# A change to a kernel

A Trainium2 kernel in raw Bass. Each change is traced through the code before it is run; then its result is given, and at the end why.

## The inputs

From the reference program:

~~~python
kernel_name = 'mk_recurrent_d2_jaxref_r8_4292d5'
~~~

The reference program's inputs, by name, type and shape:

~~~text
L0_attn_q: float32 [8, 512, 128]
L0_attn_W_query: float32 [16, 128, 8]
L0_attn_W_key: float32 [16, 128, 8]
L0_attn_W_val: float32 [16, 128, 8]
L0_attn_W_out: float32 [16, 8, 128]
L0_ffn_norm_w: float32 [128]
L0_ffn_w_macro: float32 [4, 128]
L0_ffn_w_micro: float32 [4, 2, 128]
L0_ffn_w1: float32 [8, 256, 128]
L0_ffn_w2: float32 [8, 128, 256]
L1_attn_random_phases: float32 [128]
L1_attn_W_mag: float32 [128, 128]
L1_attn_b_mag: float32 [128]
L1_attn_W_q: float32 [128, 128]
L1_attn_b_q: float32 [128]
L1_attn_ln_g: float32 [512]
L1_attn_ln_b: float32 [512]
L1_attn_W1: float32 [256, 512]
L1_attn_b1: float32 [256]
L1_attn_W2: float32 [128, 256]
L1_attn_b2: float32 [128]
L1_ffn_router_w: float32 [8, 128]
L1_ffn_w1: float32 [128, 1024]
L1_ffn_w2: float32 [1024, 128]
~~~

## The kernel

This version passes the check below. Parts that the changes do not touch are left out, as marked.

~~~python
from contextlib import ExitStack
import numpy as np
import concourse.bass as bass
from concourse import mybir
F32 = mybir.dt.float32
F32R = mybir.dt.float32r
BF16 = mybir.dt.bfloat16
ALU = mybir.AluOpType
ACT = mybir.ActivationFunctionType
AX = mybir.AxisListType
P = 128
B, S, D = 8, 512, 128
NT = S // P
H, HD = 16, 8
HJ = H // 2
PIECES = 3
# ... lines 17 to 22 left out
E0, F0 = 8, 256
C0 = E0 * F0 // P
LOOPS = 2
GROUPS = 4
E1 = 8
G1 = 2 * D
CTX = 4
# ... lines 30 to 33 left out
MAG = 2.5
# ... lines 35 to 43 left out
def build(nc, x, first, second, w1, w2, v1, v2, rows, out):
    ctx = ExitStack()
    with ctx:
# ... lines 47 to 52 left out
        def f_(name):
            return c_first[:, columns(FIRST, name)]
        def g_(name):
            return c_second[:, columns(SECOND, name)]
        ident, wq, wk, wv, wr = f_("ident"), f_("wq"), f_("wk"), f_("wv"), f_("wr")
        lower = f_("lower")
        wo, w_mag, w_q, wr1 = g_("wo"), g_("w_mag"), g_("w_q"), g_("wr1")
# ... lines 60 to 63 left out
        w2_sb, v2_sb = sb("w2_sb", [P, C0, D]), sb("v2_sb", [P, E1, D])
        rows_sb = sb("rows_sb", [1, G1 + D])
        ident_b = sb("ident_b", [P, P], BF16)
        ones = sb("ones", [P, P])
        ones_row = sb("ones_row", [P, S])
        mean_col = sb("mean_col", [P, 1])
        half_pi = sb("half_pi", [P, 1])
        tiny = sb("tiny", [P, 1])
        b_mag_half = sb("b_mag_half", [P, 1])
        minus_half = sb("minus_half", [P, NT])
        euler = sb("euler", [P, NT * E1])
        phi, cos_phi, sin_phi = sb("phi", [P, S]), sb("cos_phi", [P, S]), sb("sin_phi", [P, S])
        w1g = sb("w1g", [P, CTX, G1 + 1])
        b1_all, b2_all = sb("b1_all", [P, G1]), sb("b2_all", [P, D])
        x_next, xin = sb("x_next", [P, NT, D]), sb("xin", [P, NT, D])
        z = sb("z", [P, NT, D])
        zs = sb("zs", [P, NT, D])
        bn6, mv, rstd = sb("bn6", [P, NT, 6]), sb("mv", [P, NT, 2]), sb("rstd", [P, NT])
        bn6_n, mv_n, rstd_n = sb("bn6_n", [P, NT, 6]), sb("mv_n", [P, NT, 2]), sb("rstd_n", [P, NT])
        ssq = sb("ssq", [P, NT])
        xT = sb("xT", [P, S])
        nT = sb("nT", [P, S])
        x_hi, x_lo = sb("x_hi", [P, S], F32R), sb("x_lo", [P, S], F32R)
        parts = sb("parts", [P, 2, PIECES, S], BF16)
        rest = sb("rest", [P, 2, S])
        q_st, k_st = sb("q_st", [P, 2, HJ, S], BF16), sb("k_st", [P, HJ, S], BF16)
        v_aug = sb("v_aug", [P, NT * H, 32])
        hid = sb("hid", [P, C0, S])
        part_y = sb("part_y", [P, 2, NT, D])
        smax = sb("smax", [P, NT, H])
        mrest = sb("mrest", [P, NT, HJ])
        mp = sb("mp", [P, NT, PIECES * HJ], BF16)
        mpt = sb("mpt", [PIECES * HJ, S], BF16)
        probs = sb("probs", [P, 2, 4, S])
        o_sb = sb("o_sb", [P, S])
        oden = sb("oden", [P, NT * 4, 1])
        on = sb("on", [P, NT, 4, 32])
        hT = sb("hT", [P, S])
        gate = sb("gate", [P, NT, D])
# ... lines 103 to 111 left out
        cw = sb("cw", [P, NT, E0])
        wsum = sb("wsum", [P, NT])
        gw, first_wins = sb("gw", [P, NT, GROUPS]), sb("first_wins", [P, NT, GROUPS])
        tg, wgt, turns, phq = (probs[:, 0, n, :] for n in range(4))
        ph_abs, cq, sq, wc = (probs[:, 1, n, :] for n in range(4))
        ga = probs[:, 0, 0:2, :].rearrange("p a (t g) -> p (a t) g", t=2)
        gT = probs[:, 0, 2:4, :]
        mem = sb("mem", [P, 2, S])
        mem_r, mem_i = mem[:, 0, :], mem[:, 1, :]
        ctxt, squares = hid[:, 8:12, :], hid[:, 12:15, :]
        ws, acc, inv = sb("ws", [P, S]), sb("acc", [P, S]), sb("inv", [P, S])
# ... lines 123 to 125 left out
        scr = [nc.dram_tensor(f"scr_{n}", [PIECES, 2, HD * HJ, S], BF16).ap() for n in "qk"]
        scr_m = nc.dram_tensor("scr_m", [2, PIECES * HJ, S], BF16).ap()
        zeros = nc.dram_tensor("zeros", [PIECES, HJ, S], BF16).ap()
        ps_s = psum("ps_s", [P, 4, S])
        ps_u = psum("ps_u", [P, 2, S])
        ps_y = psum("ps_y", [P, S])
# ... lines 132 to 137 stand in the diff
        w_in = sem("w_in")
        x_in, stored, zeroed = sem("x_in"), sem("stored"), sem("zeroed")
        set_up = sem("set_up")
        set_pool, set_pe, set_act = sem("set_pool"), sem("set_pe"), sem("set_act")
        met = sem("met")
        go = {n: sem(f"go_{n}") for n in ("pe", "act", "dve", "pool")}
        body = {}
# ... lines 145 to 152 stand in the diff
            body[name] = sem(name)
# ... lines 154 to 159 stand in the diff
        after = {}
        for n in range(UNITS):
            r_ = n % ROUND_UNITS
            at = (n // ROUND_UNITS, (5, 7, 12)[r_] if r_ < 3 else 15 + (r_ - 3) * 5 // 4)
# ... lines 164 to 166 left out
        def _(e):
            def stack(in_body):
                for which in range(2):
                    e.wait_ge(w.parts_ok, which + 1)
                    e.dma_start(scr[which].rearrange("a h r n -> (h r) a n"), parts[:, which, :, :]
                                ).then_inc(w.scr_out, 16)
                if in_body:
                    e.wait_ge(w.s2_ps, 2 * 4 * NT)
                e.wait_ge(w.scr_out, 32)
                for which in range(2):
                    for half in range(2):
                        dst = k_st if which else q_st[:, half]
                        for pattern in (STACK_K if which else STACK_Q):
                            row, first_part, step, n = pattern
                            src = scr[which][first_part:first_part + 1 + step * (n - 1), half]
                            src = src.rearrange("c (k j) n -> k c (j n)", j=HJ)
                            if n > 1 and step == 0:
                                src = src.to_broadcast([HD, n, HJ * S])
# ... lines 185 to 187 left out
                for half in range(2):
                    e.dma_start(q_st[64 * half + ROWS:64 * half + ROWS + PIECES, half], zeros
                                ).then_inc(w.stack_in, 16)
            def shift(r):
                e.wait_ge(w.mpt_ok, r + 1)
                e.dma_start(scr_m[r], mpt[:, :]).then_inc(w.m_out, 16)
                e.wait_ge(w.m_out, 16 * (r + 1))
                src = scr_m[r].rearrange("(p g h a) n -> p g h a n", g=2, h=2, a=2)
                for half in range(2):
                    at = 64 * half + ROWS
                    for g in range(2):
                        e.dma_start(q_st[at:at + PIECES, half, 4 * r + 2 * g:4 * r + 2 * g + 2, :], src[:, g, half]
                                    ).then_inc(w.shift_ok, 16)
# ... lines 201 to 208 left out
            e.dma_start(hid[:, 0:4, :], w1.rearrange("p (a n) -> p a n", a=4)).then_inc(w_in, 16)
            e.dma_start(c_second[:, :], second).then_inc(second_in, 16)
            e.dma_start(rows_sb[:, :], rows).then_inc(second_in, 16)
            e.dma_start(hid[:, 4:6, :], v1.rearrange("p (a n) -> p a n", a=2)).then_inc(w_in, 16)
            e.wait_ge(set_pool, 1)
            e.dma_start(zeros, q_st[64:64 + PIECES, 0]).then_inc(zeroed, 16)
            e.wait_ge(zeroed, 16)
            stack(False)
            e.dma_start(w2_sb[:, :, :], w2.rearrange("p (c d) -> p c d", c=C0)).then_inc(v_in, 16)
            e.dma_start(v2_sb[:, :, :], v2.rearrange("p (c d) -> p c d", c=E1)).then_inc(v_in, 16)
# ... lines 219 to 239 left out
        def _(e):
            def transposed(src, dst, idt, done):
                for t in range(NT):
                    i = e.transpose(dst(t), src(t), idt)
                i.then_inc(done, 1)
            def next_T(in_body):
                e.wait_ge(w.nz_ok, 1)
# ... lines 247 to 255 stand in the diff
                    i = e.matmul(ps_s[:, 2, t * P:(t + 1) * P], nT[:, t * P:(t + 1) * P], wv, start=True, stop=True)
                i.then_inc(w.qkv_ps, 1)
            def unit(n):
                if n >= 2:
                    e.wait_ge(w.max_ok, n - 1)
                half, j = ORDER[n // 2] // HJ, ORDER[n // 2] % HJ
                for a in range(2):
                    t = 2 * (n % 2) + a
                    i = e.matmul(ps_s[:, t, :], q_st[:, half, j, t * P:(t + 1) * P], k_st[:, j, :],
                                 start=True, stop=True)
                i.then_inc(w.s1_ps, 1)
            def shift_rows(r):
                e.wait_ge(w.mp_ok, r + 1)
                e.wait_ge(w.h_ok, C0 * (r + 1))
                transposed(lambda t: mp[:, t, :], lambda t: ps_u16[0:PIECES * HJ, t * P:(t + 1) * P],
                           ident_b[:, :], w.mpt_ps)
            def second_product(bank, n, ex, t, weights, per):
                for c in range(per):
# ... lines 274 to 284 stand in the diff
                i = e.matmul(ps_y[:, 0:G1], ones[:, :], w1g[:, c, 0:G1], start=c == 0, stop=c == CTX - 1)
            for c in range(CTX):
                e.matmul(ps_m[:, 0:G1], hid[:, 8, c * P:(c + 1) * P], w1m[:, c, :], start=c == 0, stop=False)
            e.matmul(ps_m[:, 0:G1], ones[0:1, :], rows_sb[:, 0:G1], start=False, stop=True)
            i = e.matmul(ps_m[:, G1:G1 + D], ones[0:1, :], rows_sb[:, G1:G1 + D], start=True, stop=True)
            i.then_inc(set_act, 1)
            e.wait_ge(v_in, 32)
# ... lines 292 to 300 stand in the diff
                                     start=True, stop=True)
                    i.then_inc(w.lg_ps, 1)
                    e.wait_ge(w.hi_ok, loop + 1)
                    for i_ in range(C0):
                        n = C0 * loop + i_
                        if n >= 2:
                            e.wait_ge(w.h_ok, n - 1)
                        if loop and i_ == 0:
                            e.wait_ge(w.mpt_ok, 1)
                        u, cols = ps_u[:, i_ % 2, :], slice(i_ * P, (i_ + 1) * P)
# ... lines 311 to 314 left out
                        e.matmul(u, w1_hi[:, cols], x_lo[:, :], start=False, stop=True).then_inc(w.u_ps, 1)
                        for m in after.get((loop, i_), ()):
                            unit(m)
                    for ex in range(E0):
                        e.wait_ge(w.h_ok, C0 * loop + 2 * ex + 2)
# ... lines 320 to 328 stand in the diff
                    if loop == 0:
                        shift_rows(0)
                def heads(g):
                    return [(0, 2 * g), (0, 2 * g + 1), (1, 2 * g), (1, 2 * g + 1)]
                def scores(v, pair):
                    g, kt = v // NT, v % NT
                    if v == 0:
                        e.wait_ge(w.max_ok, UNITS - 1 + pair)
                        e.wait_ge(w.shift_ok, 64)
                    else:
                        e.wait_ge(w.p_ok, 2 * (v - 1) + pair + 1)
                    if g == 2 and kt == 0:
                        e.wait_ge(w.shift_ok, 128)
                    for a in range(2):
                        half, j = heads(g)[2 * pair + a]
                        i = e.matmul(ps_s[:, 2 * pair + a, :], k_st[:, j, kt * P:(kt + 1) * P], q_st[:, half, j, :],
                                     start=True, stop=True)
                    i.then_inc(w.s2_ps, 1)
                def values(v):
                    g, kt = v // NT, v % NT
                    e.wait_ge(w.p_ok, 2 * v + 2)
# ... lines 350 to 355 stand in the diff
                        i = e.matmul(ps_u[32 * a:32 * a + 32, g % 2, :], v_aug[:, kt * H + HJ * half + j, :],
                                     probs[:, v % 2, a, :], start=kt == 0, stop=kt == NT - 1,
                                     tile_position=(0, 32 * a))
                    i.then_inc(w.pv_ps, 1)
                def back(g):
                    e.wait_ge(w.o_ok, g + 1)
# ... lines 362 to 368 stand in the diff
                scores(0, 1)
                shift_rows(1)
                for v in range(4 * NT):
                    if v + 1 < 4 * NT:
                        scores(v + 1, 0)
                        scores(v + 1, 1)
# ... lines 375 to 381 stand in the diff
                e.wait_ge(w.hT_ok, 1)
# ... lines 383 to 390 stand in the diff
                e.wait_ge(w.xT_ok, LOOPS + 1)
                e.wait_ge(w.o_ok, 4)
                for t in range(NT):
# ... lines 394 to 401 stand in the diff
                for i_ in range(E1):
                    if i_ == 2:
                        e.wait_ge(w.v_ok, 1)
                    if i_ >= 4:
                        e.wait_ge(w.r_ok, i_ - 3)
                    u, cols = ps_s[:, i_ % 4, :], slice(i_ * P, (i_ + 1) * P)
                    e.matmul(u, v1_hi[:, cols], x_hi[:, :], start=True, stop=False)
                    e.matmul(u, v1_lo[:, cols], x_hi[:, :], start=False, stop=False)
                    if i_ == 0:
# ... lines 411 to 437 stand in the diff
                e.wait_ge(w.tg_ok, 1)
                e.wait_ge(w.ph_ok, 1)
                for t in range(NT):
                    e.wait_ge(w.ge_ok, t + 1)
                    for c in range(2):
                        i = e.transpose(ps_u[:, c, t * P:(t + 1) * P], ga[:, t, c * P:(c + 1) * P], ident)
# ... lines 444 to 447 left out
                for t in range(NT):
                    for c in range(2):
                        i = e.matmul(ps_u[:, 0, t * P:(t + 1) * P], gT[:, c, t * P:(t + 1) * P], w2m[:, c, :],
                                     start=c == 0, stop=c == 1)
                i.then_inc(w.mlp_ps, 1)
                second_of(7)
                meet(e, "pe")
# ... lines 455 to 463 stand in the diff
            def next_second():
                for which in range(2):
# ... lines 466 to 475 stand in the diff
            a(sin_phi[:, :], ws[:, :], ACT.Sin)
            a(cos_phi[:, :], ph_abs, ACT.Sin, bias=half_pi[:, :], scale=-1.0)
            e.wait_ge(set_act, 1)
            e.copy(b1_all[:, :], ps_m[:, 0:G1])
            e.copy(b2_all[:, :], ps_m[:, G1:G1 + D])
            meet(e, "act")
            with e.Fori(0, B):
                for loop in range(LOOPS):
                    e.wait_ge(w.zT_ps, loop + 1)
                    a(xT[:, :], ps_m[:, :], ACT.Copy, scale=f_("norm_w")).then_inc(w.xT_ok, 1)
                    for i in range(C0):
                        if i == 4:
                            e.wait_ge(w.lt_in, loop + 1)
                            a(lt[:, :, :], ld[:, :, :], ACT.Tanh, scale=0.5).then_inc(w.lt_ok, 1)
# ... lines 490 to 507 stand in the diff
                    for pair in range(2):
# ... lines 509 to 544 stand in the diff
                        e.wait_ge(w.za_ok, base if ex < 3 else n - 2)
                    weighted(LOOPS, ex, part_y[:, n % 2] if ex else gate)
                    if ex == 3:
# ... lines 548 to 550 left out
                    if ex == 5:
                        e.wait_ge(w.gT_ps, 1)
                        e.copy(gT[:, :, :], ps_u[:, :, :]).then_inc(w.gT_ok, 1)
                e.wait_ge(w.sum_ok, 1)
                a(gate[:, :, :], gate[:, :, :], ACT.Silu).then_inc(w.gate_ok, 1)
                meet(e, "act")
        @block.gpsimd
        def _(e):
            count = [0]
            def link(ins):
                count[0] += 1
                ins.then_inc(w.pool, 1)
                e.wait_ge(w.pool, count[0])
            def power(dst, src, scale, eps, done):
                link(e.tensor_scalar(dst, src, scale, eps, ALU.mult, ALU.add))
# ... lines 566 to 575 left out
            with e.Fori(0, B):
                count[0] = 0
                e.tensor_copy(xin[:, :, :], x_next[:, :, :]).then_inc(w.x_used, 1)
                def accumulate(n, ex, dst, last_in):
                    e.wait_ge(w.yc_ok, n + 1)
                    link_in = e.tensor_tensor(dst[:, :, :], dst[:, :, :], part_y[:, n % 2], ALU.add)
                    link_in.then_inc(w.za_ok, 1)
                for loop in range(LOOPS):
# ... lines 584 to 595 stand in the diff
                e.wait_ge(w.xT_ok, LOOPS + 1)
                e.tensor_tensor(ctxt[:, 0, :], xT[:, :], cos_phi[:, :], ALU.mult).then_inc(w.c01_ok, 1)
                e.wait_ge(w.sg_in, 1)
# ... lines 599 to 611 stand in the diff
                        e.wait_ge(w.var_ok, 1)
                        power(rstd[:, :], var[:, :], 1.0, 1e-5, w.rstd_ok)
                    e.wait_ge(w.yc_ok, n + 1)
                    if ex > 1:
                        e.wait_ge(w.za_ok, n - 1)
                    e.tensor_tensor(gate[:, :, :], gate[:, :, :], part_y[:, n % 2], ALU.add).then_inc(w.za_ok, 1)
                meet(e, "pool")
        @block.vector
        def _(e):
# ... lines 621 to 625 left out
            tt, ts, stt = e.tensor_tensor, e.tensor_scalar, e.scalar_tensor_tensor
            count = [0]
            def link(ins):
                count[0] += 1
                ins.then_inc(w.dve, 1)
                e.wait_ge(w.dve, count[0])
            def reduce_turns(chain, x_, t_):
                chain(ts(t_, x_, float(1 / (2 * np.pi)), ROUND, ALU.mult, ALU.add))
                chain(ts(t_, t_, ROUND, None, ALU.subtract))
                chain(stt(x_, t_, -TWO_PI_A, x_, ALU.mult, ALU.add))
                chain(stt(x_, t_, -TWO_PI_B, x_, ALU.mult, ALU.add))
            def norm_stats(src, bn, m, done):
                for t in range(NT):
                    i = e.bn_stats(bn[:, t, :], src[:, t, :])
                link(i)
# ... lines 641 to 643 left out
            def norm_apply(src, dst, m, r, done):
                for t in range(NT):
                    i = ts(dst[:, t, :], src[:, t, :], m[:, t, 0:1], r[:, t:t + 1], ALU.subtract, ALU.mult)
                i.then_inc(done, 1)
            def sum_squares(done):
                for t in range(NT):
                    i = e.tensor_tensor_reduce(zs[:, t, :], z[:, t, :], z[:, t, :], 1.0, 0.0, ALU.mult,
                                               ALU.add, ssq[:, t:t + 1])
                i.then_inc(done, 1)
            def rms_apply(r, done):
                for t in range(NT):
                    i = ts(zs[:, t, :], z[:, t, :], r[:, t:t + 1], None, ALU.mult)
                i.then_inc(done, 1)
            def next_norms():
# ... lines 658 to 665 left out
                rms_apply(rstd_n, w.nzs_ok)
            def next_rest():
                for which in range(2):
                    e.wait_ge(w.part_ok, which + 1)
                    tt(rest[:, which, :], ps_s[:, which, :], parts[:, which, 0, :], ALU.subtract
                       ).then_inc(w.rest_ok, 1)
            def next_third():
                for which in range(2):
                    e.wait_ge(w.part_ok, which + 3)
                    tt(parts[:, which, 2, :], rest[:, which, :], parts[:, which, 1, :], ALU.subtract
                       ).then_inc(w.parts_ok, 1)
# ... lines 677 to 703 left out
            e.tensor_scalar(b_mag_half[:, :], f_("b_mag"), 0.5, None, ALU.mult).then_inc(set_pe, 1)
# ... lines 705 to 715 left out
            def split_x(n):
                e.wait_ge(w.xT_ok, n)
                e.tensor_copy(x_hi[:, :], xT[:, :]).then_inc(w.hi_ok, 1)
                e.wait_ge(w.hi_ok, n)
                tt(x_lo[:, :], xT[:, :], x_hi[:, :].bitcast(F32), ALU.subtract).then_inc(w.lo_ok, 1)
            def rank_of(p, n, mask):
# ... lines 722 to 729 left out
                link(tt(b4, b4, t4, ALU.add))
                rk = rank[:, 0:NT * n].rearrange("p (t i) -> p t i", t=NT)
                link(e.tensor_reduce(rk, b4, AX.X, ALU.add))
# ... lines 733 to 737 left out
            def router0_a(loop):
                e.wait_ge(w.lg_ps, loop + 1)
                e.tensor_copy(lg[:, :, :], ps_m[:, 0:NT * 12].rearrange("p (t x) -> p t x", t=NT)
# ... lines 741 to 744 left out
                link(e.tensor_reduce(lm[:, :, 1:5], pair, AX.X, ALU.max))
                tt(ld[:, :, 0:4], lg[:, :, 0:4], lm[:, :, 0:1].to_broadcast([P, NT, 4]), ALU.subtract)
                tt(ld[:, :, 4:12].rearrange("p t (g e) -> p t g e", e=2), pair,
                   lm[:, :, 1:5].unsqueeze(3).to_broadcast([P, NT, 4, 2]), ALU.subtract).then_inc(w.lt_in, 1)
            def router0_ranks(loop):
                pair = lg[:, :, 4:12].rearrange("p t (g e) -> p t g e", e=2)
                e.wait_ge(w.lg_ok, loop + 1)
                tt(first_wins[:, :, :], pair[:, :, :, 0], pair[:, :, :, 1], ALU.is_ge)
                rank_of(lg[:, :, 0:4], 4, low4.unsqueeze(1).to_broadcast([P, NT, 4, 4]))
            def router0_b(loop):
                e.wait_ge(w.lt_ok, loop + 1)
                link(ts(ld[:, :, :], lt[:, :, :], -1.0, 1.0, ALU.mult, ALU.add))
                link(e.reciprocal(ld[:, :, :], ld[:, :, :]))
                link(stt(le[:, :, :].rearrange("p t x -> p (t x)"), lt[:, :, :].rearrange("p t x -> p (t x)"), 1.0,
                         ld[:, :, :].rearrange("p t x -> p (t x)"), ALU.add, ALU.mult))
                pair = le[:, :, 4:12].rearrange("p t (g e) -> p t g e", e=2)
                e.tensor_reduce(lm[:, :, 0:1], le[:, :, 0:4], AX.X, ALU.add)
                e.tensor_reduce(lm[:, :, 1:5], pair, AX.X, ALU.add)
                link(stt(gw[:, :, :], rank[:, 0:NT * 4].rearrange("p (t i) -> p t i", t=NT), 1.5, le[:, :, 0:4],
                         ALU.is_lt, ALU.mult))
                link(e.tensor_reduce(wsum[:, :], gw[:, :, :], AX.X, ALU.add))
                ts(lm[:, :, 1:5], lm[:, :, 1:5], 1e-9, 1.0, ALU.mult, ALU.add)
                link(stt(wsum[:, :], lm[:, :, 0], 1e-9, wsum[:, :], ALU.mult, ALU.add))
                link(tt(lm[:, :, 1:5], lm[:, :, 1:5], bcast(wsum[:, :], 4), ALU.mult))
                link(e.reciprocal(lm[:, :, 1:5], lm[:, :, 1:5]))
                link(tt(gw[:, :, :], gw[:, :, :], lm[:, :, 1:5], ALU.mult))
                cwp = cw[:, :, :].rearrange("p t (g e) -> p t g e", e=2)
                link(tt(cwp[:, :, :, 0], first_wins[:, :, :], gw[:, :, :], ALU.mult))
                tt(cwp[:, :, :, 1], gw[:, :, :], cwp[:, :, :, 0], ALU.subtract).then_inc(w.cw_ok, 1)
            def max_of(n):
                e.wait_ge(w.s1_ps, n + 1)
                t = 2 * (n % 2)
                e.tensor_reduce(smax[:, t:t + 2, n // 2], ps_s[:, t:t + 2, :], AX.X, ALU.max).then_inc(w.max_ok, 1)
            def negated_maxima(r):
                e.wait_ge(w.max_ok, ROUND_UNITS * (r + 1))
                if r:
                    e.wait_ge(w.mpt_ps, r)
                sm = smax[:, :, HJ * r:HJ * (r + 1)]
                link(ts(mp[:, :, 0:HJ], sm, -1.0, None, ALU.mult))
                link(stt(mrest[:, :, :], sm, -1.0, mp[:, :, 0:HJ], ALU.mult, ALU.subtract))
                link(e.tensor_copy(mp[:, :, HJ:2 * HJ], mrest[:, :, :]))
                tt(mp[:, :, 2 * HJ:3 * HJ], mrest[:, :, :], mp[:, :, HJ:2 * HJ], ALU.subtract
                   ).then_inc(w.mp_ok, 1)
            with e.Fori(0, B):
                count[0] = 0
                for loop in range(LOOPS):
                    split_x(loop + 1)
                    router0_a(loop)
                    router0_ranks(loop)
                    first_unit = ROUND_UNITS * loop
                    max_of(first_unit)
# ... lines 796 to 815 stand in the diff
                        e.wait_ge(w.oN_ps, g)
                    e.tensor_copy(o_sb[:, :], ps_u[:, g % 2, :]).then_inc(w.o_ok, 1)
                    e.wait_ge(w.oN_ps, g + 1)
                    src = ps_m[:, :].rearrange("p (a k) -> p a k", k=32)
                    link(e.reciprocal(oden[:, :, :], src[:, :, HD:HD + 1]))
                    dst = on[:, :, g, :].rearrange("p t (a v) -> p t a v", v=HD)
                    tt(dst, ps_m[:, :].rearrange("p (t a k) -> p t a k", t=NT, k=32)[:, :, :, 0:HD],
# ... lines 823 to 833 stand in the diff
                e.wait_ge(w.x1_ok, 1)
                norm_stats(x1, bn6, mv, w.stats_ok)
                next_rest()
                e.wait_ge(w.rstd_ok, 2)
                norm_apply(x1, yn, mv, rstd, w.yn_ok)
                next_v()
                split_x(LOOPS + 1)
# ... lines 841 to 872 stand in the diff
                e.wait_ge(w.sq_ok, 3)
                link(tt(mem_i, mem_i, cq, ALU.mult))
                e.wait_ge(w.rot_in, 2)
                tt(ctxt[:, 2, :], wc, turns, ALU.add).then_inc(w.ri_ok, 1)
                tt(ctxt[:, 3, :], mem_i, ws[:, :], ALU.subtract).then_inc(w.ri_ok, 1)
                e.wait_ge(w.sg_ok, 1)
                link(ts(le[:, :, 0:E1], le[:, :, 0:E1], 1.0, None, ALU.add))
                link(e.reciprocal(lg[:, :, 0:E1], le[:, :, 0:E1]))
                rk = rank_of(lg[:, :, 0:E1], E1, low8.unsqueeze(1).to_broadcast([P, NT, E1, E1]))
                link(stt(cw[:, :, :], rk, 1.5, lg[:, :, 0:E1], ALU.is_lt, ALU.mult))
                link(e.tensor_reduce(wsum[:, :], cw[:, :, :], AX.X, ALU.add))
# ... lines 884 to 889 stand in the diff
                tt(var[:, :], stat[:, :, 1], var[:, :], ALU.subtract).then_inc(w.var_ok, 1)
                e.wait_ge(w.rstd_ok, 3)
                for t in range(NT):
                    stt(ga[:, t, :], ps_s[:, t, 0:G1], rstd[:, t:t + 1], b1_all[:, :], ALU.mult, ALU.add
                        ).then_inc(w.ga_ok, 1)
                e.wait_ge(stored, 16)
                e.nop().then_inc(stored, -16)
# ... lines 897 to 904 stand in the diff
                            gate[:, t, :], ALU.mult, ALU.add)
                i.then_inc(w.sum_ok, 1)
                e.wait_ge(w.gate_ok, 2)
                link(tt(of, of, gf, ALU.mult))
                tt(of, of, x1f, ALU.add).then_inc(w.out_ok, 1)
                meet(e, "dve")
_INPUTS = ("x", "first", "second", "w1", "w2", "v1", "v2", "rows")
def _layouts(i):
    a = {k: np.asarray(v) for k, v in i.items()}
    by_half = lambda v: v.reshape(2, HJ, D, HD).transpose(2, 0, 3, 1).reshape(D, D)
    column = lambda v: v.reshape(-1, P).T
    first = dict(
        ident=np.eye(P, dtype=np.float32),
# ... lines 918 to 920 left out
        wr=np.concatenate([a["L0_ffn_w_macro"], a["L0_ffn_w_micro"].reshape(E0, D)]).T,
# ... lines 922 to 924 left out
        b_q=column(a["L1_attn_b_q"]),
        ln_g=column(a["L1_attn_ln_g"]),
        ln_b=column(a["L1_attn_ln_b"]),
        pos=np.broadcast_to(np.arange(S, dtype=np.float32), (P, S)),
    )
    return a, first, column
def kernel(**inputs):
# ... lines 932 to 938 left out
    second = dict(
        wo=a["L0_attn_W_out"].reshape(2, 4, 2, HD, D).transpose(1, 0, 2, 3, 4).reshape(D, D),
        w_mag=a["L1_attn_W_mag"].T,
        w_q=a["L1_attn_W_q"].T,
        w2m=a["L1_attn_W2"].reshape(D, 2, P).transpose(2, 1, 0).reshape(P, G1),
        wr1=a["L1_ffn_router_w"].T,
        w1m=a["L1_attn_W1"].reshape(G1, CTX, P).transpose(2, 1, 0).reshape(P, CTX * G1),
    )
    arrays = dict(
# ... lines 948 to 950 left out
        w1=a["L0_ffn_w1"].reshape(E0 * F0, D).T,
        w2=a["L0_ffn_w2"].reshape(E0, D, 2, P).transpose(3, 0, 2, 1).reshape(P, C0 * D),
        v1=a["L1_ffn_w1"],
        v2=a["L1_ffn_w2"].reshape(E1, P, D).transpose(1, 0, 2).reshape(P, E1 * D),
# ... lines 955 to 962 left out
    args.append(nc.dram_tensor("out_0", (B, S, D), F32, kind="ExternalOutput").ap())
    build(nc, *args)
    return run(nc, [sent], core_ids=[0]).results[0]["out_0"]
~~~

## The check

Each version is built for the chip and then run in the instruction-level simulator with its race detector on. The run must end, and the outputs must be finite and agree with the reference within bounds. A version can fail by a data race, a semaphore race, a deadlock, NaN or inf, wrong values, a read of memory that it has not written, or a refusal by the build. The simulator fills memory that was never written with NaN and refuses most reads of bytes that still belong to an earlier tile.

## Change 1, to the kernel above

~~~diff
--- before.py
+++ after.py
@@ -132,6 +132,8 @@
         ps_m = psum("ps_m", [P, S])
         ps_u16 = ps_u[:, 0, :].bitcast(BF16)
         y_bank = (ps_y, ps_m)
+        def last_bank(t):
+            return ps_m if t < NT // 2 else ps_u[:, 1, :]
         def sem(name):
             return ctx.enter_context(nc.semaphore(name))
         first_in, second_in, v_in = sem("first_in"), sem("second_in"), sem("v_in")
@@ -145,8 +147,8 @@
         for name in (
             "nstats_ok nrstd_ok nz_ok nssq_ok nzs_ok nzT_ps nT_ok qkv_ps part_ok rest_ok parts_ok v_ok "
             "scr_out stack_in x_used ssq_ok rstd_ok zs_ok z_ok zT_ps xT_ok hi_ok lo_ok lg_ps lg_ok lt_in lt_ok "
-            "cw_ok u_ps h_ok y_ps yc_ok za_ok s1_ps max_ok mp_ok mpt_ps mpt_ok m_out shift_ok s2_ps p_ok "
-            "pv_ps o_ok oN_ps on_ok onT_ps hT_ok att_ps gate_ok x1_ok stats_ok yn_ok ynb_ok mq_ps r_ok tg_ok ph_ok "
+            "cw_ok u_ps h_ok y_ps yc_ok za_ok zc_ok s1_ps max_ok mp_ok mpt_ps mpt_ok m_out shift_ok s2_ps p_ok "
+            "pv_ps o_ok oN_ps on_ok onT_ps hT_ok att_ps gate_ok x1_ok stats_ok yn_ok ynb_ok mq_ps r_ok b_ok tg_ok ph_ok "
             "sc_ok acc_ok inv_in mem_ok f_ps a_ok sg_in sg_ok c01_ok rot_in ri_ok sq_ok g_ps var_ok ga_ok "
             "ge_ok gT_ps gT_ok mlp_ps sum_ok out_ok dve pool"
         ).split():
@@ -154,6 +156,7 @@
         numbers = sorted(int(s.num) for s in body.values())
         assert numbers[-1] - numbers[0] == len(numbers) - 1
         w = type("W", (), body)
+        POOL_SQUARES = range(2, 6)
         UNITS = 2 * H
         ROUND_UNITS = UNITS // 2
         ORDER = [half * HJ + 2 * g + a for g in range(4) for half in range(2) for a in range(2)]
@@ -247,9 +250,10 @@
                 if in_body:
                     e.wait_ge(w.p_ok, 2 * 4 * NT)
                 transposed(lambda t: z[:, t, :], lambda t: ps_s[:, 3, t * P:(t + 1) * P], ident, w.nzT_ps)
-            def next_qk():
+            def next_q():
                 e.wait_ge(w.nT_ok, 1)
                 e.matmul(ps_s[:, 0, :], wq, nT[:, :], start=True, stop=True).then_inc(w.qkv_ps, 1)
+            def next_k():
                 e.matmul(ps_s[:, 1, :], wk, nT[:, :], start=True, stop=True).then_inc(w.qkv_ps, 1)
             def next_v():
                 for t in range(NT):
@@ -274,11 +278,12 @@
                     m = per * ex + c
                     i = e.matmul(bank[:, t * P:(t + 1) * P], hid[:, m, t * P:(t + 1) * P], weights[:, m, :],
                                  start=c == 0, stop=c == per - 1)
-                if t == NT - 1:
+                if t == NT - 1 or (n < LOOPS and ex == E0 - 1 and t == NT // 2 - 1):
                     i.then_inc(w.y_ps, 1)
             e.wait_ge(first_in, 16)
             next_T(False)
-            next_qk()
+            next_q()
+            next_k()
             next_v()
             e.wait_ge(set_pe, 1)
             for c in range(CTX):
@@ -292,9 +297,11 @@
             meet(e, "pe")
             with e.Fori(0, B):
                 for loop in range(LOOPS):
-                    if loop:
-                        e.wait_ge(w.zs_ok, 1)
-                    transposed(lambda t: zs[:, t, :], lambda t: ps_m[:, t * P:(t + 1) * P], ident, w.zT_ps)
+                    for t in range(NT):
+                        if loop:
+                            e.wait_ge(w.zs_ok, t + 1)
+                        i = e.transpose(ps_m[:, t * P:(t + 1) * P], zs[:, t, :], ident)
+                    i.then_inc(w.zT_ps, 1)
                     e.wait_ge(w.xT_ok, loop + 1)
                     for t in range(NT):
                         i = e.matmul(ps_m[:, t * 12:(t + 1) * 12], xT[:, t * P:(t + 1) * P], wr,
@@ -320,9 +327,10 @@
                         if ex == 1:
                             e.wait_ge(w.lg_ok, loop + 1)
                         if ex >= 2:
-                            e.wait_ge(w.yc_ok, (E0 - 1) * loop + ex - 1)
+                            e.wait_ge(w.yc_ok, (E0 - 2) * loop + ex - 1)
                         for t in range(NT):
-                            second_product(y_bank[ex % 2], loop, ex, t, w2_sb, 2)
+                            bank = last_bank(t) if ex == E0 - 1 else y_bank[ex % 2]
+                            second_product(bank, loop, ex, t, w2_sb, 2)
                             if t % 2:
                                 for m in after.get((loop, C0 + 2 * ex + t // 2), ()):
                                     unit(m)
@@ -350,6 +358,8 @@
                     if kt == 0:
                         if g >= 2:
                             e.wait_ge(w.o_ok, g - 1)
+                        elif g == 1:
+                            e.wait_ge(w.z_ok, 2 * NT * LOOPS)
                         else:
                             e.wait_ge(w.mpt_ok, 2)
                     for a, (half, j) in enumerate(heads(g)):
@@ -362,7 +372,7 @@
                     if g:
                         e.wait_ge(w.on_ok, g)
                     else:
-                        e.wait_ge(w.z_ok, LOOPS)
+                        e.wait_ge(w.z_ok, 2 * NT * LOOPS)
                     transposed(lambda t: o_sb[:, t * P:(t + 1) * P], lambda t: ps_m[:, t * P:(t + 1) * P],
                                ident, w.oN_ps)
                 scores(0, 0)
@@ -375,7 +385,9 @@
                     values(v)
                     if v % NT == 1 and v > NT:
                         back(v // NT - 1)
+                next_T(True)
                 back(3)
+                next_q()
                 e.wait_ge(w.on_ok, 4)
                 transposed(lambda t: on[:, t, :, :].rearrange("p g k -> p (g k)"),
                            lambda t: ps_m[:, t * P:(t + 1) * P], ident, w.onT_ps)
@@ -383,8 +395,7 @@
                 for t in range(NT):
                     i = e.matmul(ps_y[:, t * P:(t + 1) * P], hT[:, t * P:(t + 1) * P], wo, start=True, stop=True)
                 i.then_inc(w.att_ps, 1)
-                next_T(True)
-                next_qk()
+                next_k()
                 next_v()
                 e.wait_ge(w.yn_ok, 1)
                 transposed(lambda t: yn[:, t, :], lambda t: ps_m[:, t * P:(t + 1) * P], ident, w.zT_ps)
@@ -394,8 +405,8 @@
                     i = e.matmul(ps_m[:, t * E1:(t + 1) * E1], xT[:, t * P:(t + 1) * P], wr1,
                                  start=True, stop=True)
                 i.then_inc(w.lg_ps, 1)
-                e.matmul(ps_u[:, 0, :], w_q, xT[:, :], start=True, stop=True).then_inc(w.mq_ps, 1)
-                e.matmul(ps_u[:, 1, :], w_mag, xT[:, :], start=True, stop=True).then_inc(w.mq_ps, 1)
+                e.matmul(ps_u[:, 0, :], w_mag, xT[:, :], start=True, stop=True).then_inc(w.mq_ps, 1)
+                e.matmul(ps_u[:, 1, :], w_q, xT[:, :], start=True, stop=True).then_inc(w.mq_ps, 1)
                 e.wait_ge(w.hi_ok, LOOPS + 1)
                 e.wait_ge(w.rest_ok, 2)
                 e.wait_ge(w.part_ok, 2)
@@ -411,27 +422,35 @@
                         e.wait_ge(w.lo_ok, LOOPS + 1)
                     e.matmul(u, v1_hi[:, cols], x_lo[:, :], start=False, stop=True).then_inc(w.f_ps, 1)
                 def second_of(ex):
-                    e.wait_ge(w.a_ok, ex + 1)
+                    if ex in POOL_SQUARES:
+                        e.wait_ge(w.b_ok, ex - POOL_SQUARES[0] + 1)
+                    else:
+                        e.wait_ge(w.a_ok, ex + 1 if ex < POOL_SQUARES[0] else ex + 1 - len(POOL_SQUARES))
                     if ex == 0:
                         e.wait_ge(w.x1_ok, 1)
                     if ex == 1:
                         e.wait_ge(w.sg_in, 1)
                     if ex >= 2:
-                        e.wait_ge(w.yc_ok, (E0 - 1) * LOOPS + ex - 1)
+                        e.wait_ge(w.yc_ok, (E0 - 2) * LOOPS + ex - 1)
                     for t in range(NT):
                         second_product(y_bank[ex % 2], LOOPS, ex, t, v2_sb, 1)
                 second_of(0)
                 second_of(1)
+                e.wait_ge(w.r_ok, E1)
+                e.wait_ge(w.c01_ok, 2)
+                for t in range(NT):
+                    for c in range(2):
+                        e.matmul(ps_s[:, t, 0:G1 + 1], ctxt[:, c, t * P:(t + 1) * P], w1g[:, c, :],
+                                 start=c == 0, stop=False)
                 e.wait_ge(w.sq_ok, 3)
-                e.wait_ge(w.r_ok, E1)
                 e.wait_ge(w.ri_ok, 2)
                 for t in range(NT):
+                    for c in range(2, CTX):
+                        e.matmul(ps_s[:, t, 0:G1 + 1], ctxt[:, c, t * P:(t + 1) * P], w1g[:, c, :],
+                                 start=False, stop=c == CTX - 1)
                     for c in range(3):
                         i = e.matmul(ps_s[:, t, G1 + 1:G1 + 2], squares[:, c, t * P:(t + 1) * P],
                                      mean_col[:, :], start=c == 0, stop=c == 2)
-                    for c in range(CTX):
-                        i = e.matmul(ps_s[:, t, 0:G1 + 1], ctxt[:, c, t * P:(t + 1) * P], w1g[:, c, :],
-                                     start=c == 0, stop=c == CTX - 1)
                 i.then_inc(w.g_ps, 1)
                 for ex in range(2, 5):
                     second_of(ex)
@@ -455,9 +474,10 @@
         @block.scalar
         def _(e):
             a = e.activation
-            def next_first():
+            def next_T():
                 e.wait_ge(w.nzT_ps, 1)
                 e.copy(nT[:, :], ps_s[:, 3, :]).then_inc(w.nT_ok, 1)
+            def next_first():
                 for which in range(2):
                     e.wait_ge(w.qkv_ps, which + 1)
                     e.copy(parts[:, which, 0, :], ps_s[:, which, :]).then_inc(w.part_ok, 1)
@@ -466,10 +486,11 @@
                     e.wait_ge(w.rest_ok, which + 1)
                     e.copy(parts[:, which, 1, :], rest[:, which, :]).then_inc(w.part_ok, 1)
             def weighted(n, ex, dst):
-                e.wait_ge(w.y_ps, E0 * n + ex + 1)
+                e.wait_ge(w.y_ps, (E0 + 1) * n + ex + 1)
                 for t in range(NT):
                     i = a(dst[:, t, :], y_bank[ex % 2][:, t * P:(t + 1) * P], ACT.Copy, scale=cw[:, t, ex:ex + 1])
                 i.then_inc(w.yc_ok, 1)
+            next_T()
             next_first()
             next_second()
             e.wait_ge(set_up, 8)
@@ -490,18 +511,14 @@
                         e.wait_ge(w.u_ps, C0 * loop + i + 1)
                         a(hid[:, i, :], ps_u[:, i % 2, :], ACT.Silu).then_inc(w.h_ok, 1)
                     e.wait_ge(w.cw_ok, loop + 1)
-                    for ex in range(E0 - 1):
-                        n = (E0 - 1) * loop + ex
+                    for ex in range(E0 - 2):
+                        n = (E0 - 2) * loop + ex
                         if n >= 2:
                             e.wait_ge(w.za_ok, n - 1)
                         weighted(loop, ex, part_y[:, n % 2])
-                    if loop == LOOPS - 1:
-                        e.wait_ge(w.z_ok, LOOPS)
-                        a(gate[:, :, :], z[:, :, :], ACT.Silu).then_inc(w.gate_ok, 1)
-                    e.wait_ge(w.mpt_ps, loop + 1)
-                    if loop:
-                        e.wait_ge(w.m_out, 16)
-                    e.copy(mpt[:, :], ps_u16[0:PIECES * HJ, 0:S]).then_inc(w.mpt_ok, 1)
+                    if loop == 0:
+                        e.wait_ge(w.mpt_ps, 1)
+                        e.copy(mpt[:, :], ps_u16[0:PIECES * HJ, 0:S]).then_inc(w.mpt_ok, 1)
                 for v in range(4 * NT):
                     if v >= 2:
                         e.wait_ge(w.pv_ps, v - 1)
@@ -509,36 +526,36 @@
                         e.wait_ge(w.s2_ps, 2 * v + pair + 1)
                         a(probs[:, v % 2, 2 * pair:2 * pair + 2, :], ps_s[:, 2 * pair:2 * pair + 2, :], ACT.Exp,
                           scale=float(HD) ** -0.5).then_inc(w.p_ok, 1)
+                next_T()
                 e.wait_ge(w.onT_ps, 1)
                 e.copy(hT[:, :], ps_m[:, :]).then_inc(w.hT_ok, 1)
+                e.wait_ge(w.zc_ok, 1)
+                a(gate[:, :, :], gate[:, :, :], ACT.Silu).then_inc(w.gate_ok, 1)
                 next_first()
                 e.wait_ge(w.zT_ps, LOOPS + 1)
                 e.copy(xT[:, :], ps_m[:, :]).then_inc(w.xT_ok, 1)
                 next_second()
-                e.wait_ge(w.mq_ps, 2)
-                a(tg, ps_u[:, 1, :], ACT.Tanh, bias=b_mag_half[:, :], scale=0.5).then_inc(w.tg_ok, 1)
-                a(squares[:, 2, :], xT[:, :], ACT.Square).then_inc(w.sq_ok, 1)
+                e.wait_ge(w.mq_ps, 1)
+                a(tg, ps_u[:, 0, :], ACT.Tanh, bias=b_mag_half[:, :], scale=0.5).then_inc(w.tg_ok, 1)
                 def relu(i):
                     e.wait_ge(w.f_ps, i + 1)
                     a(hid[:, i, :], ps_s[:, i % 4, :], ACT.Relu).then_inc(w.r_ok, 1)
-                for i in range(4):
+                e.wait_ge(w.acc_ok, 1)
+                a(acc[:, :], acc[:, :], ACT.Sqrt, bias=tiny[:, :], scale=MAG).then_inc(w.inv_in, 1)
+                for i in range(6):
                     relu(i)
                 e.wait_ge(w.ph_ok, 2)
                 a(sq, phq, ACT.Sin).then_inc(w.sc_ok, 1)
                 a(cq, ph_abs, ACT.Sin, bias=half_pi[:, :], scale=-1.0).then_inc(w.sc_ok, 1)
-                e.wait_ge(w.acc_ok, 1)
-                a(acc[:, :], acc[:, :], ACT.Sqrt, bias=tiny[:, :], scale=MAG).then_inc(w.inv_in, 1)
-                for i in range(4, E1):
+                for i in range(6, E1):
                     relu(i)
-                    e.wait_ge(w.r_ok, i + 1)
-                    e.wait_ge(w.a_ok, i)
-                    a(hid[:, i, :], hid[:, i, :], ACT.Square).then_inc(w.a_ok, 1)
+                a(squares[:, 2, :], xT[:, :], ACT.Square).then_inc(w.sq_ok, 1)
                 for c in range(2):
                     e.wait_ge(w.mem_ok, c + 1)
                     a(squares[:, c, :], mem[:, c, :], ACT.Square).then_inc(w.sq_ok, 1)
                 e.wait_ge(w.cw_ok, LOOPS + 1)
                 e.wait_ge(w.x1_ok, 1)
-                base = (E0 - 1) * LOOPS
+                base = (E0 - 2) * LOOPS
                 for ex in range(E1 - 1):
                     n = base + ex
                     if ex:
@@ -584,12 +601,14 @@
                     if loop:
                         e.wait_ge(w.ssq_ok, 1)
                         power(rstd[:, :], ssq[:, :], 1.0 / D, 1e-6, w.rstd_ok)
-                        e.wait_ge(w.zs_ok, 1)
-                    for ex in range(E0 - 1):
-                        n = (E0 - 1) * loop + ex
+                        e.wait_ge(w.zs_ok, NT)
+                    for ex in range(E0 - 2):
+                        n = (E0 - 2) * loop + ex
                         if ex:
                             e.wait_ge(w.za_ok, n)
                         accumulate(n, ex, z, n)
+                e.wait_ge(w.z_ok, 2 * NT * LOOPS)
+                e.tensor_copy(gate[:, :, :], z[:, :, :]).then_inc(w.zc_ok, 1)
                 next_norms()
                 e.wait_ge(w.stats_ok, 1)
                 power(rstd[:, :], mv[:, :, 1], 1.0, 1e-5, w.rstd_ok)
@@ -599,13 +618,23 @@
                 e.tensor_tensor(le[:, :, 0:E1], euler[:, :].rearrange("p (t x) -> p t x", t=NT),
                                 ld[:, :, 0:E1], ALU.pow).then_inc(w.sg_ok, 1)
                 e.tensor_tensor(ctxt[:, 1, :], xT[:, :], sin_phi[:, :], ALU.mult).then_inc(w.c01_ok, 1)
+                for which in range(2):
+                    e.wait_ge(w.part_ok, which + 3)
+                    e.tensor_tensor(parts[:, which, 2, :], rest[:, which, :], parts[:, which, 1, :], ALU.subtract
+                                    ).then_inc(w.parts_ok, 1)
                 e.tensor_tensor(yn[:, :, :], yn[:, :, :], b2_all[:, :].unsqueeze(1).to_broadcast([P, NT, D]), ALU.add
                                 ).then_inc(w.ynb_ok, 1)
+                for i in POOL_SQUARES[:2]:
+                    e.wait_ge(w.r_ok, i + 1)
+                    e.tensor_tensor(hid[:, i, :], hid[:, i, :], hid[:, i, :], ALU.mult).then_inc(w.b_ok, 1)
                 e.wait_ge(w.mem_ok, 1)
                 e.wait_ge(w.sc_ok, 2)
                 e.tensor_tensor(wc, mem_r, cq, ALU.mult).then_inc(w.rot_in, 1)
                 e.tensor_tensor(ws[:, :], mem_r, sq, ALU.mult).then_inc(w.rot_in, 1)
-                base = (E0 - 1) * LOOPS
+                for i in POOL_SQUARES[2:]:
+                    e.wait_ge(w.r_ok, i + 1)
+                    e.tensor_tensor(hid[:, i, :], hid[:, i, :], hid[:, i, :], ALU.mult).then_inc(w.b_ok, 1)
+                base = (E0 - 2) * LOOPS
                 for ex in range(1, E1 - 1):
                     n = base + ex
                     if ex == 2:
@@ -796,20 +825,29 @@
                     router0_b(loop)
                     for n in range(first_unit + 1, first_unit + ROUND_UNITS):
                         max_of(n)
-                    e.wait_ge(w.y_ps, E0 * (loop + 1))
-                    e.wait_ge(w.za_ok, (E0 - 1) * (loop + 1))
+                    if loop:
+                        negated_maxima(loop)
+                        e.wait_ge(w.mpt_ps, 2)
+                        e.wait_ge(w.m_out, 16)
+                        e.tensor_copy(mpt[:, :], ps_u16[0:PIECES * HJ, 0:S]).then_inc(w.mpt_ok, 1)
+                    e.wait_ge(w.za_ok, (E0 - 2) * (loop + 1))
                     e.wait_ge(w.cw_ok, loop + 1)
-                    for t in range(NT):
-                        i = stt(z[:, t, :], y_bank[(E0 - 1) % 2][:, t * P:(t + 1) * P], cw[:, t, E0 - 1:E0], z[:, t, :],
-                                ALU.mult, ALU.add)
-                    i.then_inc(w.z_ok, 1)
-                    e.wait_ge(w.z_ok, loop + 1)
+                    for ex in range(E0 - 2, E0):
+                        for t in range(NT):
+                            if ex == E0 - 2 and t == 0:
+                                e.wait_ge(w.y_ps, (E0 + 1) * loop + ex + 1)
+                            if ex == E0 - 1:
+                                e.wait_ge(w.y_ps, (E0 + 1) * loop + ex + 1 + t // (NT // 2))
+                            bank = last_bank(t) if ex == E0 - 1 else y_bank[ex % 2]
+                            stt(z[:, t, :], bank[:, t * P:(t + 1) * P], cw[:, t, ex:ex + 1], z[:, t, :],
+                                ALU.mult, ALU.add).then_inc(w.z_ok, 1)
+                    e.wait_ge(w.z_ok, 2 * NT * (loop + 1))
                     if loop == 0:
                         sum_squares(w.ssq_ok)
-                    negated_maxima(loop)
-                    if loop == 0:
+                        negated_maxima(loop)
                         e.wait_ge(w.rstd_ok, 1)
-                        rms_apply(rstd, w.zs_ok)
+                        for t in range(NT):
+                            ts(zs[:, t, :], z[:, t, :], rstd[:, t:t + 1], None, ALU.mult).then_inc(w.zs_ok, 1)
                 for g in range(4):
                     e.wait_ge(w.pv_ps, NT * (g + 1))
                     if g:
@@ -823,11 +861,12 @@
                        oden[:, :, 0].rearrange("p (t a) -> p t a", t=NT).unsqueeze(3).to_broadcast([P, NT, 4, HD]),
                        ALU.mult).then_inc(w.on_ok, 1)
                     if g == 0:
-                        e.wait_ge(w.gate_ok, 1)
+                        e.wait_ge(w.zc_ok, 1)
                         next_norms()
                 flat = lambda v: v[:, :, :].rearrange("p t d -> p (t d)")
                 x1f, xf, ynf, of, gf = flat(x1), flat(xin), flat(yn), flat(outb), flat(gate)
                 e.wait_ge(w.att_ps, 1)
+                e.wait_ge(w.gate_ok, 1)
                 e.wait_ge(w.x_used, 1)
                 link(tt(x1f, ps_y[:, :], gf, ALU.mult))
                 tt(x1f, x1f, xf, ALU.add).then_inc(w.x1_ok, 1)
@@ -841,32 +880,29 @@
                 e.wait_ge(w.lg_ps, LOOPS + 1)
                 ts(ld[:, :, 0:E1], ps_m[:, 0:NT * E1].rearrange("p (t x) -> p t x", t=NT), -1.0, None, ALU.mult
                    ).then_inc(w.sg_in, 1)
-                next_third()
-                e.wait_ge(w.mq_ps, 1)
-                stt(phq, ps_u[:, 0, :], f_("b_q"), phi[:, :], ALU.add, ALU.add).then_inc(w.ph_ok, 1)
+                e.wait_ge(w.tg_ok, 1)
+                e.tensor_tensor_scan(acc[:, :], tg, ones_row[:, :], 0.0, ALU.add, ALU.add
+                                     ).then_inc(w.acc_ok, 1)
+                link(stt(wgt, tg, 1.0, xT[:, :], ALU.add, ALU.mult))
+                tt(wc, wgt, cos_phi[:, :], ALU.mult)
+                link(tt(ws[:, :], wgt, sin_phi[:, :], ALU.mult))
+                e.wait_ge(w.mq_ps, 2)
+                stt(phq, ps_u[:, 1, :], f_("b_q"), phi[:, :], ALU.add, ALU.add).then_inc(w.ph_ok, 1)
                 e.wait_ge(w.ph_ok, 1)
                 reduce_turns(link, phq, turns)
                 stt(ph_abs, phq, -1.0, phq, ALU.mult, ALU.max)
                 ts(phq, phq, PI_BELOW, -PI_BELOW, ALU.min, ALU.max).then_inc(w.ph_ok, 1)
-                e.wait_ge(w.tg_ok, 1)
-                e.tensor_tensor_scan(acc[:, :], tg, ones_row[:, :], 0.0, ALU.add, ALU.add
-                                     ).then_inc(w.acc_ok, 1)
                 def squared(i):
                     e.wait_ge(w.r_ok, i + 1)
                     tt(hid[:, i, :], hid[:, i, :], hid[:, i, :], ALU.mult).then_inc(w.a_ok, 1)
-                squared(0)
-                squared(1)
-                link(stt(wgt, tg, 1.0, xT[:, :], ALU.add, ALU.mult))
-                tt(wc, wgt, cos_phi[:, :], ALU.mult)
-                link(tt(ws[:, :], wgt, sin_phi[:, :], ALU.mult))
-                squared(2)
-                squared(3)
                 e.tensor_tensor_scan(mem_r, ones_row[:, :], wc, 0.0, ALU.mult, ALU.add)
                 link(e.tensor_tensor_scan(mem_i, ones_row[:, :], ws[:, :], 0.0, ALU.mult, ALU.add))
                 e.wait_ge(w.inv_in, 1)
                 link(e.reciprocal(inv[:, :], acc[:, :]))
                 stt(mem_r, mem_r, MAG, inv[:, :], ALU.mult, ALU.mult).then_inc(w.mem_ok, 1)
                 stt(mem_i, mem_i, MAG, inv[:, :], ALU.mult, ALU.mult).then_inc(w.mem_ok, 1)
+                squared(0)
+                squared(1)
                 e.wait_ge(w.sc_ok, 2)
                 e.wait_ge(w.mem_ok, 2)
                 tt(turns, mem_i, sq, ALU.mult)
@@ -884,6 +920,8 @@
                 link(ts(wsum[:, :], wsum[:, :], 1e-20, None, ALU.add))
                 link(e.reciprocal(wsum[:, :], wsum[:, :]))
                 tt(cw[:, :, :], cw[:, :, :], bcast(wsum[:, :], E1), ALU.mult).then_inc(w.cw_ok, 1)
+                squared(6)
+                squared(7)
                 e.wait_ge(w.g_ps, 1)
                 link(e.tensor_copy(stat[:, :, :], ps_s[:, :, G1:G1 + 2]))
                 link(tt(var[:, :], stat[:, :, 0], stat[:, :, 0], ALU.mult))
@@ -897,8 +935,8 @@
                 e.wait_ge(w.mlp_ps, 1)
                 e.wait_ge(w.ynb_ok, 1)
                 link(tt(of, ps_u[:, 0, :], ynf, ALU.add))
-                e.wait_ge(w.y_ps, E0 * LOOPS + E1)
-                e.wait_ge(w.za_ok, (E0 - 1) * LOOPS + E1 - 2)
+                e.wait_ge(w.y_ps, (E0 + 1) * LOOPS + E1)
+                e.wait_ge(w.za_ok, (E0 - 2) * LOOPS + E1 - 2)
                 e.wait_ge(w.cw_ok, LOOPS + 1)
                 for t in range(NT):
                     i = stt(gate[:, t, :], y_bank[(E1 - 1) % 2][:, t * P:(t + 1) * P], cw[:, t, E1 - 1:E1],
~~~

### Trace

1. Hunks in order.
- `last_bank`: `ps_m` for t<2, `ps_u[:, 1, :]` for t≥2.
- New semaphores `zc_ok`, `b_ok`; `POOL_SQUARES = range(2, 6)`.
- `next_qk` split; `next_T(True)` and `next_q` move ahead, around `back(3)`.
- `y_ps` gains one increment per loop, at ex 7, t 1.
- PE loop start: per-t `zs_ok` waits. `yc_ok` constants go from 7 to 6 per loop.
- `values` at g 1 and `back(0)` wait `z_ok` 16.
- `mq` products swap banks; `second_of` picks `a_ok` or `b_ok`; the `ps_s` ctxt products split into c 0-1 and c 2-3.
- ACT: ex 6 leaves `weighted`; `mpt` copy only in loop 0; gate Silu in place; relu, Square and Sqrt reordered.
- Pool: z to gate copy, third pieces of `parts`, squares 2-5.
- DVE: second `mpt` copy, z updates for ex 6 and 7, per-t `zs`, tg chain first, squares 0, 1, 6, 7.

2. `y_ps` counts. PE gives 1 for each of ex 0-6, and 2 for ex 7 (t 1, t 3): 9 per loop. ACT waits `(E0 + 1) * n + ex + 1`: loop 1, ex 0 needs 10. DVE waits 9*loop+7 for ex 6, then 8 for t 0-1 and 9 for t 2-3. In the tail, `n < LOOPS` is false, so one each: 18+8=26 at the end. The numbers agree.

3. Bank reuse. ex 7 writes `ps_m` after `yc_ok` 6*loop+6, so ACT has read ex 5 out of `ps_m`. Its other half goes to `ps_u` bank 1; is u 15 still unread there? `e.wait_ge(w.h_ok, C0 * loop + 2 * ex + 2)` is 16 at ex 7, loop 0. Loop 1 overwrites only after `zs_ok`, which follows the DVE wait `z_ok` 8. In loop 1 the next bank-1 writer is `values(4)`, held by `z_ok` 16, and `ps_m` is held by the same value in `back(0)`.

4. `za_ok` and `part_y`. Loops give 6 each, 12. Tail ex 1 is n=13, buffer 1, last used by n=11, added at `za_ok` 12. ex 3 waits 13, the add of n=13. The DVE end waits 12+8-2=18, after six gate adds. All six are produced.

5. `mpt`. Loop 0: ACT copies after `mpt_ps` 1. Loop 1: DVE runs `negated_maxima(1)`, waits `mpt_ps` 2 and `m_out` 16, then copies and increments `mpt_ok` to 2. Could two engines' increments meet one wait? PE passes `mpt_ok` 1 before loop 1's u products, long before its second shift transposes, so the ACT increment precedes the DVE one. PE reaches `shift_rows(1)` after `scores(0, 1)`, needing `max_ok` 32 and `mp_ok` 2, both given before the DVE waits. No cycle here.

6. DVE z update, run for loop 0. After `za_ok` 6 and `cw_ok` 1, the ex 6 pass issues four instructions writing z[0], z[1], z[2], z[3], each `.then_inc(w.z_ok, 1)`. The ex 7 pass then waits `y_ps` 8 and issues `stt(z[:, t, :], bank..., cw..., z[:, t, :], ALU.mult, ALU.add)` for t 0, which reads the z[0] written four instructions earlier on the same engine. Does any wait between them cover that write? The only waits there are `y_ps` 8 and, at t 2, `y_ps` 9, raised by PE. PE's ex 7 products wait `yc_ok` and `h_ok`, neither of which comes after this DVE write. `z_ok` is first awaited at `2 * NT * (loop + 1)`, 8, after all eight updates.

7. Could queue order alone close it? The Trainium skill's VectorE page says the drain does not make a same-engine read-after-write safe, and treats it as needing a semaphore; it also records that one intervening DVE op removed the stale read in the measured cases. Here three lie between, so the values may well be right. That is an observation about staleness, not an order given by a semaphore. The surrounding code waits on such pairs: `link` in every chain, `e.wait_ge(w.hi_ok, n)` inside `split_x`, `e.wait_ge(w.ph_ok, 1)` after `phq`, and `za_ok` n in Pool. The eight `z_ok` increments per loop have the per-tile form that such a wait would use, yet none names an intermediate value. The pair stays open in both loops, for all four t.

8. Gate and z. Pool copies z after `z_ok` 16; DVE waits `zc_ok` 1 before `next_norms`, the next writer of z. ACT waits `zc_ok` before Silu; DVE reads gate after `gate_ok` 1. Closed by those lines.

9. `next_T(True)`: writes `ps_s` bank 3 after `p_ok` 32. `next_q` waits `nT_ok`, and ACT runs `next_T` before its `onT_ps` wait, so PE and ACT do not cross. `next_k` and `next_v` follow on the same PE queue, with `nT` present.

10. Tail on ACT and DVE. ACT waits `acc_ok` after tg; DVE needs only tg and `ones_row` for that scan. ACT needs `ph_ok` 2 after relu 5; DVE reaches it with no relu wait. DVE `squared(0)` needs `r_ok` 1, already given. `mq` bank 0 is read by ACT and bank 1 by DVE, so no clash.

11. Squares and thirds. Pool increments `b_ok` 1-4 for ex 2-5; DVE's `a_ok` is 1, 2, 3, 4 for ex 0, 1, 6, 7, matching `ex + 1 - len(POOL_SQUARES)`, which is 3 at ex 6. Pool's third piece waits `part_ok` 3, after ACT's read of `rest`; all operands are SBUF, as GpSimd requires.

12. Split accumulation. Each t has its own bank; start at c 0, then c 1, 2, 3 with no first product in that bank between. The column G1+1 group starts only after c 3, and clearing bits leaves the data alone. `r_ok` 8 frees the banks.

13. Weighing. Counts, banks and cross-engine order close. What remains is the unsynchronised read of z by the ex 7 update after the ex 6 update on the vector engine, present on every schedule from the first trip. The race detector is expected to report it before any value is compared; a detector that accepts vector queue order would let the version through.

Verdict before the run: it fails with a data race (chance of passing: 17 in 100).

### Result

The version failed with a data race.

~~~text
RaceCondition: Single-core race (core 0)
READ(z) without proper synchronization with prior op WRITE(z) which is DVE instruction #113, but this READ is only synchronized with DVE instructions through #110.
Prior Instruction I-1654 : DVE TensorScalarPtr wait:S[y_ps]>=7 out=[dt.float32@z_set:[[512, 128], [1, 128]]] in=[dt.float32@ps_y_set:[[512, 128], [1, 128]], dt.float32@cw_set+6:[[32, 128], [1, 1]], dt.float32@z_set:[[512, 128], [1, 128]]] op0=AluOpType.mult reverse0=False op1=AluOpType.add reverse1=False apply_transpose=False is_tensor_scalar_addr=False is_scalar_tensor_tensor=True is_tensor_tensor_scan=False negate_second_output=False  update:S[z_ok]++1
Current Instruction I-1659 : DVE TensorScalarPtr wait:S[y_ps]>=8 out=[dt.float32@z_set:[[512, 128], [1, 128]]] in=[dt.float32@ps_m_set:[[512, 128], [1, 128]], dt.float32@cw_set+7:[[32, 128], [1, 1]], dt.float32@z_set:[[512, 128], [1, 128]]] op0=AluOpType.mult reverse0=False op1=AluOpType.add reverse1=False apply_transpose=False is_tensor_scalar_addr=False is_scalar_tensor_tensor=True is_tensor_tensor_scan=False negate_second_output=False  update:S[z_ok]++1
~~~

## Trying a fix

Step 6 found this fault: WRITE(z) #113 is the ex 6 `stt` on z[0] (I-1654, `y_ps` 7), the READ is I-1659 (`y_ps` 8), covered only through #110. A repair needs a `z_ok` wait between the passes; a wait for all four increments covers every t in both loops.

~~~diff
--- before.py
+++ after.py
@@ -834,4 +834,6 @@
                     e.wait_ge(w.cw_ok, loop + 1)
                     for ex in range(E0 - 2, E0):
+                        if ex == E0 - 1:
+                            e.wait_ge(w.z_ok, 2 * NT * loop + NT)
                         for t in range(NT):
                             if ex == E0 - 2 and t == 0:
~~~

The new wait asks for `z_ok` 4 in loop 0 and 12 in loop 1. All counted increments stand earlier on the vector queue, so no cycle arises, and the next four increments are ordered after the wait. Each ex 7 read and overwrite of z is then covered. The remaining risk is a second fault hidden by this early report, in the reordered tail or in left-out lines; the printed counts and bank reuse there agree. Chance of passing: 83 in 100.

The patched version passed the check.

The run confirms that the printed check passes with the wait in place; the patched version was not run on a chip. The patch cures the fault. At ex 7, t 0, it waits for all four ex 6 updates, though that update reads only z[0]; a wait for `2 * NT * loop + t + 1` inside the t loop would ask only for the ex 6 updates up to t. That form was not run. No other printed place shows the same slip.

## Why change 1 failed

The detector's rule decides the case: order in the vector queue does not count as synchronisation for a read after a write. The Trainium skill's VectorE page agrees that the drain does not make such a read safe. Before the change ex 6 reached z through Pool, covered by `e.wait_ge(w.za_ok, (E0 - 1) * (loop + 1))`, and the vector engine updated each z[t] once per loop. Harm on a chip is unclear and was not run.

The trace in hindsight. The forecast was right. Step 6 decided the case, and step 7 kept the pair open although three instructions lie between.

Step 10 is false in "needs `r_ok` 1, already given". The vector engine reaches `squared(0)` after `inv_in` 1, and ACT issues `relu(0)` after the Sqrt that raises `inv_in`, so `r_ok` may still be 0. The wait can still be met, since `relu(0)` needs only `f_ps` 1.

Step 8 calls `next_norms` "the next writer of z"; its z-writing lines are left out.

The first result settles the doubt in step 13: the detector does not take vector queue order as synchronisation for this pair. The patched version passed, so no second fault lay behind the first one in the check.

To carry over. When an instruction reads what an earlier one on the same engine wrote, as when a change moves an accumulation step onto the engine that does the next step in place, check that a wait or an explicit drain between them covers the first update: a wait for its increment, for that of a later compute instruction on the same queue, or for one that another engine's instruction raises after that engine waited for the update. A wait on the matmul's semaphore does not cover it unless the matmul itself was ordered after that update.
